# Two graph layers over a dense adjacency with residuals and layer norms

A Trainium2 kernel in raw Bass, and a series of changes to it. Each change is traced through the code, then its result is given.

The sync engine loads weights, constants and `xT`, then streams `adj_chunks` through a 16-slot `ring`, forwards for the first layer and backwards, 16 chunks at a time, for the second. The tensor engine folds the weights, forms the x products for `y`, `g` and `z`, and then runs two loops of 8 blocks, each accumulating 32 chunks into `agg` and turning `agg_sb` into row tiles in `tiles_ps`. Scalar copies `agg` to `agg_sb`, takes squares and square roots, and stores the output; vector adds the residuals, completes the degrees, refines the inverse roots and scales the rows. Order between engines, and where needed inside vector, comes only from semaphore counts such as `chunk_used`, `agg_copied`, `tiles_done`, `rows_mixed` and `dve_step`.

## The reference

~~~python
import numpy as np
import jax
import jax.numpy as jnp
def _softmax(x, axis=-1):
    return jax.nn.softmax(x, axis=axis)
def _gelu(x):
    return jax.nn.gelu(x, approximate=True)
def _silu(x):
    return jax.nn.silu(x)
def _sigmoid(x):
    return jax.nn.sigmoid(x)
def _layernorm(x, axis=-1, eps=1e-05):
    m = jnp.mean(x, axis=axis, keepdims=True)
    v = jnp.var(x, axis=axis, keepdims=True)
    return (x - m) / jnp.sqrt(v + eps)
def _scatter_add(tgt, idx, src, axis=0):
    return tgt.at[idx].add(src)
def _segment_sum(src, seg, n):
    return jax.ops.segment_sum(src, seg, n)
kernel_name = 'mk_adj_resnorm_d2_adj_r2_d65467'
def setup_inputs(seed: int=0):
    np.random.seed(seed)
    _w = jnp.asarray
    def _rec_inputs():
        import jax
        import jax.numpy as jnp
        _gk = jax.random.key(seed)
        x = -0.000929 + 1 * jax.random.normal(jax.random.fold_in(_gk, 1), (8192, 64), jnp.float32)
        _a = jax.random.bernoulli(jax.random.fold_in(_gk, 2), 0.000976562, (8192, 8192))
        _a = jnp.logical_or(_a, jnp.swapaxes(_a, -1, -2))
        _a = jnp.logical_or(_a, jnp.eye(8192, dtype=bool))
        _af = _a.astype(jnp.float32)
        _af = _af * jax.random.uniform(jax.random.fold_in(_gk, 3), (8192, 8192), jnp.float32, 0.05, 1)
        adj = _af
        return (x, adj)
    x, adj = _rec_inputs()
    def _L0_gnn_setup():
        import jax, jax.numpy as jnp
        import numpy as np
        N = 8192
        IN_C = 64
        OUT_C = 64
        key = jax.random.key(seed)
        k1, k2, k3 = jax.random.split(key, 3)
        x = jax.random.normal(k1, (N, IN_C), dtype=jnp.float32)
        adj = jax.random.uniform(k2, (N, N), dtype=jnp.float32)
        scale = jnp.sqrt(6.0 / (IN_C + OUT_C))
        weight = jax.random.uniform(k3, (IN_C, OUT_C), dtype=jnp.float32, minval=-scale, maxval=scale)
        return {'x': x, 'adj': adj, 'weight': weight}
    _L0_gnn_all = _L0_gnn_setup()
    _L0_gnn_in = {k: v for k, v in _L0_gnn_all.items() if k in ('weight',)}
    del _L0_gnn_all
    def _L1_gnn_setup():
        import jax, jax.numpy as jnp
        import numpy as np
        N = 8192
        IN_C = 64
        OUT_C = 64
        key = jax.random.key(seed)
        k1, k2, k3 = jax.random.split(key, 3)
        g_data = jax.random.normal(k1, (N, IN_C), dtype=jnp.float32)
        g_adj = jax.random.uniform(k2, (N, N), dtype=jnp.float32)
        bound = 1.44 * np.sqrt(6.0 / (IN_C + OUT_C))
        W = jax.random.uniform(k3, (IN_C, OUT_C), dtype=jnp.float32, minval=-bound, maxval=bound)
        return {'g_data': g_data, 'g_adj': g_adj, 'W': W}
    _L1_gnn_all = _L1_gnn_setup()
    _L1_gnn_in = {k: v for k, v in _L1_gnn_all.items() if k in ('W',)}
    del _L1_gnn_all
    return {'x': x, 'adj': adj, 'L0_gnn_weight': _L0_gnn_in['weight'], 'L1_gnn_W': _L1_gnn_in['W']}
def reference(x, adj, L0_gnn_weight, L1_gnn_W):
    import jax
    import jax.numpy as jnp
    def _L0_gnn_ref(x, adj, weight):
        import jax, jax.numpy as jnp
        import numpy as np
        N = 8192
        IN_C = 64
        OUT_C = 64
        agg = adj @ x
        return agg @ weight
    def _L1_gnn_ref(g_data, g_adj, W):
        import jax, jax.numpy as jnp
        import numpy as np
        N = 8192
        IN_C = 64
        OUT_C = 64
        n = g_adj.shape[0]
        a = g_adj + jnp.eye(n, dtype=g_adj.dtype)
        deg = a.sum(axis=1)
        dinv = jnp.where(deg > 0, deg ** (-0.5), 0.0)
        a_norm = dinv[:, None] * a * dinv[None, :]
        out = a_norm @ g_data
        out = out @ W
        return out
    x = _layernorm(x + _L0_gnn_ref(x, adj, L0_gnn_weight), axis=-1)
    x = _layernorm(x + _L1_gnn_ref(x, adj, L1_gnn_W), axis=-1)
    return x
_drawn_inputs = setup_inputs
def setup_inputs(seed=0):
    import zlib
    import numpy as np
    out = dict(_drawn_inputs(seed))
    spreads = {}
    factors = {}
    for name, (base, spread) in spreads.items():
        noise = np.random.default_rng([zlib.crc32(name.encode()), seed]).standard_normal(out[name].shape)
        drawn = base * np.exp(spread * noise) if base else spread * noise
        out[name] = jnp.asarray(drawn.astype(out[name].dtype))
    for name, factor in factors.items():
        out[name] = (out[name] * factor).astype(out[name].dtype)
    return out
~~~

## The kernel

This version passes the check below.

~~~python
from contextlib import ExitStack
import concourse.bass as bass
from concourse import mybir
F32 = mybir.dt.float32
ALU = mybir.AluOpType
ACT = mybir.ActivationFunctionType
AX_X = mybir.AxisListType.X
P = 128
EPS = 1e-5
TINY = 1.1754944e-38
CHUNK_TILES = 2
RING = 16
COLS = 512
BLOCK = 2 * COLS
GROUP = 4
def two_layers(nc, adj_chunks, xT_halves, weights, consts, out):
    n_chunks = adj_chunks.shape[0]
    D = weights.shape[1] // 3
    N = 2 * xT_halves.shape[1]
    BLOCKS = N // BLOCK
    TILES = N // P
    BT = BLOCK // P
    HT = BT // 2
    CHUNKS = TILES // CHUNK_TILES
    HALVES = n_chunks // RING
    GROUPS = TILES // GROUP
    assert 2 * D == P and CHUNKS == 2 * RING and HALVES == 2 * BLOCKS
    with ExitStack() as ctx:
        def sb(name, shape):
            return ctx.enter_context(nc.sbuf_tensor(name, shape, F32))
        def psum(name, shape):
            return ctx.enter_context(nc.psum_tensor(name, shape, F32))
        def sem(name):
            return ctx.enter_context(nc.semaphore(name))
        ring = sb("ring", [P, RING, CHUNK_TILES, BLOCK])
        xT = sb("xT", [P, N // 2])
        w_sb = sb("w_sb", [P, 3 * D])
        c_sb = sb("c_sb", [P, 4 * D])
        w1c = sb("w1c", [P, D])
        from_x = sb("from_x", [P, 3 * D])
        from_agg = sb("from_agg", [P, 2 * D])
        y = sb("y", [P, TILES, D])
        g = sb("g", [P, TILES, D])
        z = sb("z", [P, TILES, D])
        dinv = sb("dinv", [P, TILES])
        agg_sb = sb("agg_sb", [P, COLS])
        mixed = sb("mixed", [P, BT, D])
        squares = sb("squares", [P, BT, D])
        out_sb = sb("out_sb", [P, BT, D])
        sums = sb("sums", [P, BT])
        stat = sb("stat", [P, 2 * BT])
        root = sb("root", [P, 2 * BT])
        rs = sb("rs", [P, 2 * BT])
        ra = sb("ra", [P, 2 * BT])
        rb = sb("rb", [P, 2 * BT])
        mask = sb("mask", [P, BT])
        gain = sb("gain", [P, BT])
        cent, ident = c_sb[:, 0:D], c_sb[:, D:2 * D]
        expand, expandT = c_sb[:, 2 * D:3 * D], c_sb[:, 3 * D:4 * D]
        w0T, w1T = w_sb[:, 0:D], w_sb[:, D:2 * D]
        agg = psum("agg", [P, COLS])
        tiles_ps = psum("tiles_ps", [P, BT, P])
        x_ps = psum("x_ps", [P, 2, GROUP, 4 * D])
        deg_ps = x_ps[:, :, 0, 0:HT]
        weights_loaded = sem("weights_loaded")
        x_loaded = sem("x_loaded")
        chunk_loaded = [sem(f"chunk_loaded{s}") for s in range(RING)]
        chunk_used = sem("chunk_used")
        folds_done = sem("folds_done")
        folds_copied = sem("folds_copied")
        consts_copied = sem("consts_copied")
        y_ones = sem("y_ones")
        x_products = sem("x_products")
        x_copied = [sem(f"x_copied_by_{e}") for e in ("scalar", "vector")]
        agg_copied = sem("agg_copied")
        tiles_done = sem("tiles_done")
        rows_mixed = sem("rows_mixed")
        squared = sem("squared")
        stat_ready = sem("stat_ready")
        rooted = sem("rooted")
        z_ready = sem("z_ready")
        out_ready = sem("out_ready")
        out_stored = sem("out_stored")
        dve_step = sem("dve_step")
        block = ctx.enter_context(nc.Block())
        @block.sync
        def _(sp):
            sp.dma_start(w_sb[:], weights).then_inc(weights_loaded, 16)
            sp.dma_start(c_sb[:], consts).then_inc(weights_loaded, 16)
            sp.dma_start(xT[:], xT_halves).then_inc(x_loaded, 16)
            for s in range(RING):
                sp.dma_start(ring[:, s], adj_chunks[s]).then_inc(chunk_loaded[s], 16)
            with sp.Fori(1, HALVES) as m:
                for s in range(RING):
                    sp.wait_ge(chunk_used, RING * m + (s + 1 - RING))
                    sp.dma_start(ring[:, s], adj_chunks[bass.ds(RING * m + s, 1)].squeeze(0)
                                 ).then_inc(chunk_loaded[s], 16)
            with sp.Fori(0, HALVES - 1) as q:
                first = sp.snap(q * -RING + (HALVES - 2) * RING)
                for s in range(RING):
                    sp.wait_ge(chunk_used, RING * q + (RING * HALVES + s + 1))
                    sp.dma_start(ring[:, s],
                                 adj_chunks[bass.ds(first + s, 1)].squeeze(0)
                                 ).then_inc(chunk_loaded[s], 16)
        @block.tensor
        def _(pe):
            def add_chunk(stationary, half, s, first, last):
                for k in range(CHUNK_TILES):
                    t = (half * RING + s) * CHUNK_TILES + k
                    for a in range(2):
                        mm = pe.matmul(agg[D * a:D * a + D, :], stationary[:, t, :],
                                       ring[:, s, k, COLS * a:COLS * a + COLS],
                                       start=first and k == 0, stop=last and k == CHUNK_TILES - 1)
                return mm
            pe.wait_ge(weights_loaded, 32)
            for a in range(2):
                lo, hi = D * a, D * a + D
                pe.matmul(agg[lo:hi, 0:D], w0T[lo:hi], cent[lo:hi], start=True, stop=True)
                mm = pe.matmul(agg[lo:hi, D:2 * D], w1T[lo:hi], cent[lo:hi], start=True, stop=True)
            mm.then_inc(folds_done, 1)
            pe.wait_ge(folds_copied, 1)
            for a in range(2):
                lo, hi = D * a, D * a + D
                pe.matmul(agg[lo:hi, 2 * D:3 * D], cent[lo:hi], w1c[lo:hi], start=True, stop=True)
                mm = pe.matmul(agg[lo:hi, 3 * D:4 * D], expandT[lo:hi], w1c[lo:hi],
                               start=True, stop=True)
            mm.then_inc(folds_done, 1)
            pe.wait_ge(folds_copied, 2)
            pe.wait_ge(consts_copied, 1)
            pe.wait_ge(x_loaded, 16)
            for q in range(GROUPS):
                if q >= 2:
                    pe.wait_ge(x_copied[q % 2], q // 2)
                for k in range(GROUP):
                    a, col = divmod((q * GROUP + k) * P, N // 2)
                    mm = pe.matmul(x_ps[:, q % 2, k, 0:3 * D], xT[D * a:D * a + D, col:col + P],
                                   from_x[D * a:D * a + D, :], start=True, stop=True)
                mm.then_inc(x_products, 1)
            for reader in x_copied:
                pe.wait_ge(reader, GROUPS // 2)
            with pe.Fori(0, BLOCKS) as b:
                for c in range(CHUNKS):
                    half, s = divmod(c, RING)
                    pe.wait_ge(chunk_loaded[s], 32 * b + 16 * (half + 1))
                    add_chunk(y, half, s, c == 0, c == CHUNKS - 1).then_inc(chunk_used, 1)
                pe.wait_ge(agg_copied, b + 1)
                for t in range(BT):
                    a, q = divmod(t, HT)
                    part = agg_sb[D * a:D * a + D, q * P:(q + 1) * P]
                    pe.matmul(tiles_ps[:, t, :], part, from_agg[D * a:D * a + D, :],
                              start=True, stop=True)
                    mm = pe.matmul(deg_ps[:, a, q:q + 1], part, ident[D * a:D * a + D, D - 1:D],
                                   start=True, stop=True)
                mm.then_inc(tiles_done, 1)
            with pe.Fori(0, BLOCKS) as b:
                pe.wait_ge(z_ready, BLOCKS - 1)
                for c in range(CHUNKS):
                    half, s = 1 - c // RING, c % RING
                    if c * CHUNK_TILES == TILES // 2 - BT:
                        pe.wait_ge(z_ready, BLOCKS)
                    pe.wait_ge(chunk_loaded[s], 32 * b + 16 * (HALVES + c // RING))
                    add_chunk(z, half, s, c == 0, c == CHUNKS - 1).then_inc(chunk_used, 1)
                pe.wait_ge(agg_copied, b + (BLOCKS + 1))
                for t in range(BT):
                    a, q = divmod(t, HT)
                    mm = pe.matmul(tiles_ps[:, t, 0:D],
                                   agg_sb[D * a:D * a + D, q * P:(q + 1) * P],
                                   ident[D * a:D * a + D, :], start=True, stop=True)
                mm.then_inc(tiles_done, 1)
        @block.scalar
        def _(act):
            act.wait_ge(weights_loaded, 32)
            nc.scalar.copy(from_x[:, D:2 * D], cent)
            nc.scalar.copy(from_agg[:, 0:D], expand).then_inc(consts_copied, 1)
            for q in range(0, GROUPS, 2):
                act.wait_ge(x_products, q + 1)
                rows = slice(q * GROUP, (q + 1) * GROUP)
                nc.scalar.copy(y[:, rows, 0:D - 1], x_ps[:, 0, :, 0:D - 1])
                nc.scalar.copy(g[:, rows, :], x_ps[:, 0, :, D:2 * D])
                nc.scalar.copy(z[:, rows, :], x_ps[:, 0, :, 2 * D:3 * D]).then_inc(x_copied[0], 1)
            with act.Fori(0, BLOCKS) as b:
                act.wait_ge(chunk_used, CHUNKS * b + CHUNKS)
                nc.scalar.copy(agg_sb[:], agg[:]).then_inc(agg_copied, 1)
                act.wait_ge(rows_mixed, b + 1)
                nc.scalar.activation(squares[:], g[:, bass.ds(BT * b, BT), :], ACT.Square
                                     ).then_inc(squared, 1)
                act.wait_ge(stat_ready, b + 1)
                nc.scalar.activation(root[:], stat[:], ACT.Sqrt).then_inc(rooted, 1)
            with act.Fori(0, BLOCKS) as b:
                act.wait_ge(chunk_used, CHUNKS * b + CHUNKS * (BLOCKS + 1))
                nc.scalar.copy(agg_sb[:], agg[:]).then_inc(agg_copied, 1)
                act.wait_ge(rows_mixed, b + (BLOCKS + 1))
                nc.scalar.activation(squares[:], mixed[:], ACT.Square).then_inc(squared, 1)
                act.wait_ge(stat_ready, b + (BLOCKS + 1))
                nc.scalar.activation(root[:, 0:BT], stat[:, 0:BT], ACT.Sqrt).then_inc(rooted, 1)
                act.wait_ge(out_ready, b + 1)
                act.dma_start(out[bass.ds(b * -1 + (BLOCKS - 1), 1)].squeeze(0), out_sb[:]
                              ).then_inc(out_stored, 16)
                act.wait_ge(out_stored, 16 * b + 16)
        @block.vector
        def _(dve):
            v = nc.vector
            V1, V2 = 11, 8
            S2 = V1 * BLOCKS
            def inverse_root(n, at):
                v.reciprocal(rs[:, 0:n], root[:, 0:n]).then_inc(dve_step, 1)
                dve.wait_ge(dve_step, at + 1)
                v.tensor_tensor(ra[:, 0:n], stat[:, 0:n], rs[:, 0:n], ALU.mult).then_inc(dve_step, 1)
                dve.wait_ge(dve_step, at + 2)
                v.tensor_tensor(rb[:, 0:n], ra[:, 0:n], rs[:, 0:n], ALU.mult).then_inc(dve_step, 1)
                dve.wait_ge(dve_step, at + 3)
                v.tensor_scalar(ra[:, 0:n], rb[:, 0:n], -0.5, 1.5, ALU.mult, ALU.add
                                ).then_inc(dve_step, 1)
                dve.wait_ge(dve_step, at + 4)
                v.tensor_tensor(rb[:, 0:n], ra[:, 0:n], rs[:, 0:n], ALU.mult).then_inc(dve_step, 1)
                dve.wait_ge(dve_step, at + 5)
            def over_features(column):
                return column.unsqueeze(2).to_broadcast([P, BT, D])
            v.memset(y[:, :, D - 1:D], 1.0).then_inc(y_ones, 1)
            dve.wait_ge(folds_done, 1)
            v.tensor_copy(from_x[:, 0:D], agg[:, 0:D])
            v.tensor_copy(w1c[:], agg[:, D:2 * D]).then_inc(folds_copied, 1)
            dve.wait_ge(folds_done, 2)
            v.tensor_copy(from_x[:, 2 * D:3 * D], agg[:, 2 * D:3 * D])
            v.tensor_copy(from_agg[:, D:2 * D], agg[:, 3 * D:4 * D]).then_inc(folds_copied, 1)
            for q in range(1, GROUPS, 2):
                dve.wait_ge(x_products, q + 1)
                rows = slice(q * GROUP, (q + 1) * GROUP)
                v.tensor_copy(y[:, rows, 0:D - 1], x_ps[:, 1, :, 0:D - 1])
                v.tensor_copy(g[:, rows, :], x_ps[:, 1, :, D:2 * D])
                v.tensor_copy(z[:, rows, :], x_ps[:, 1, :, 2 * D:3 * D]).then_inc(x_copied[1], 1)
            for reader in x_copied:
                dve.wait_ge(reader, GROUPS // 2)
            with dve.Fori(0, BLOCKS) as b:
                gb = g[:, bass.ds(BT * b, BT), :]
                zb = z[:, bass.ds(BT * b, BT), :]
                deg = stat[:, BT:2 * BT]
                dve.wait_ge(tiles_done, b + 1)
                v.tensor_tensor(gb, tiles_ps[:, :, 0:D], gb, ALU.add).then_inc(rows_mixed, 1)
                v.tensor_scalar(mask[:].rearrange("p (a q) -> p a q", a=2), deg_ps, 1.0, None, ALU.add).then_inc(dve_step, 1)
                v.tensor_tensor(zb, tiles_ps[:, :, D:2 * D], zb, ALU.add)
                dve.wait_ge(dve_step, V1 * b + 1)
                v.tensor_scalar(deg, mask[:], TINY, None, ALU.max).then_inc(dve_step, 1)
                dve.wait_ge(dve_step, V1 * b + 2)
                v.tensor_scalar(mask[:], mask[:], 0.0, None, ALU.is_gt).then_inc(dve_step, 1)
                dve.wait_ge(squared, b + 1)
                v.reduce_sum(sums[:], squares[:], AX_X).then_inc(dve_step, 1)
                dve.wait_ge(dve_step, V1 * b + 4)
                v.tensor_scalar(stat[:, 0:BT], sums[:], 1.0 / D, EPS, ALU.mult, ALU.add
                                ).then_inc(stat_ready, 1)
                dve.wait_ge(rooted, b + 1)
                inverse_root(2 * BT, V1 * b + 4)
                v.tensor_tensor(dinv[:, bass.ds(BT * b, BT)], rb[:, BT:2 * BT], mask[:], ALU.mult
                                ).then_inc(dve_step, 1)
                v.tensor_tensor(gb, gb, over_features(rb[:, 0:BT]), ALU.mult)
                dve.wait_ge(dve_step, V1 * b + 10)
                v.tensor_tensor(gain[:], dinv[:, bass.ds(BT * b, BT)], rb[:, 0:BT], ALU.mult
                                ).then_inc(dve_step, 1)
                dve.wait_ge(dve_step, V1 * b + 11)
                v.tensor_tensor(zb, zb, over_features(gain[:]), ALU.mult).then_inc(z_ready, 1)
            dve.wait_ge(z_ready, BLOCKS)
            with dve.Fori(0, BLOCKS) as b:
                row_tile = dve.snap(b * -BT + (BLOCKS - 1) * BT)
                gb = g[:, bass.ds(row_tile, BT), :]
                zb = z[:, bass.ds(row_tile, BT), :]
                db = dinv[:, bass.ds(row_tile, BT)]
                dve.wait_ge(tiles_done, b + (BLOCKS + 1))
                v.tensor_tensor(mixed[:], tiles_ps[:, :, 0:D], zb, ALU.add).then_inc(dve_step, 1)
                dve.wait_ge(dve_step, V2 * b + (S2 + 1))
                v.tensor_tensor(mixed[:], mixed[:], over_features(db), ALU.mult
                                ).then_inc(dve_step, 1)
                dve.wait_ge(dve_step, V2 * b + (S2 + 2))
                v.tensor_tensor(mixed[:], mixed[:], gb, ALU.add).then_inc(rows_mixed, 1)
                dve.wait_ge(squared, b + (BLOCKS + 1))
                v.reduce_sum(sums[:], squares[:], AX_X).then_inc(dve_step, 1)
                dve.wait_ge(dve_step, V2 * b + (S2 + 3))
                v.tensor_scalar(stat[:, 0:BT], sums[:], 1.0 / D, EPS, ALU.mult, ALU.add
                                ).then_inc(stat_ready, 1)
                dve.wait_ge(rooted, b + (BLOCKS + 1))
                inverse_root(BT, V2 * b + (S2 + 3))
                v.tensor_tensor(out_sb[:], mixed[:], over_features(rb[:, 0:BT]), ALU.mult
                                ).then_inc(out_ready, 1)
def kernel(x, adj, L0_gnn_weight, L1_gnn_W):
    import numpy as np
    import concourse.bacc as bacc
    from concourse.bass_utils import run_bass_kernel_spmd
    N, D = x.shape
    blocks, chunks = N // BLOCK, N // P // CHUNK_TILES
    both_halves = lambda a: np.ascontiguousarray(np.concatenate([a, a], axis=0))
    adj = np.asarray(adj).reshape(blocks, BLOCK, chunks, CHUNK_TILES, P)
    adj_chunks = np.ascontiguousarray(adj.transpose(0, 2, 4, 3, 1)).reshape(
        blocks * chunks, P, CHUNK_TILES, BLOCK)
    xT = np.asarray(x).T
    xT_halves = np.concatenate([xT[:, :N // 2], xT[:, N // 2:]], axis=0)
    w0, w1 = np.asarray(L0_gnn_weight), np.asarray(L1_gnn_W)
    weights = both_halves(np.concatenate([w0.T, w1.T, w1], axis=1))
    expand = np.eye(D, dtype=np.float32)
    expand[:, D - 1] = -1.0
    expand[D - 1, :] = 0.0
    ident = np.eye(D, dtype=np.float32)
    cent = ident - np.float32(1.0 / D)
    consts = both_halves(np.concatenate([cent, ident, expand, expand.T], axis=1))
    arrays = {"adj_chunks": adj_chunks, "xT_halves": np.ascontiguousarray(xT_halves),
              "weights": weights, "consts": consts}
    nc = bacc.Bacc("TRN2", target_bir_lowering=False, num_devices=1)
    args = [nc.dram_tensor(name, a.shape, F32, kind="ExternalInput").ap()
            for name, a in arrays.items()]
    out = nc.dram_tensor("out", (blocks, P, BLOCK // P, D), F32, kind="ExternalOutput").ap()
    two_layers(nc, *args, out)
    r = run_bass_kernel_spmd(nc, [arrays], core_ids=[0])
    got = r.results[0]["out"].reshape(blocks, P, BLOCK // P, D)
    return np.ascontiguousarray(got.transpose(0, 2, 1, 3)).reshape(N, D)
~~~

## The check

Each version is built for the chip and then run in the instruction-level simulator with its race detector on. The run must end, and the outputs must be finite and agree with the reference within bounds. A version can fail by a data race (a PSUM bank conflict among them), a semaphore race, a deadlock, NaN or inf, wrong values, a read of memory that it has not written, or a refusal by the build. The simulator fills memory that was never written with NaN and refuses most reads of bytes that still belong to an earlier tile.

## Change 1, to the kernel above

~~~diff
--- before.py
+++ after.py
@@ -74,6 +74,7 @@
         x_copied = [sem(f"x_copied_by_{e}") for e in ("scalar", "vector")]
         agg_copied = sem("agg_copied")
         tiles_done = sem("tiles_done")
+        tiles_read = sem("tiles_read")
         rows_mixed = sem("rows_mixed")
         squared = sem("squared")
         stat_ready = sem("stat_ready")
@@ -144,6 +145,7 @@
                     pe.wait_ge(chunk_loaded[s], 32 * b + 16 * (half + 1))
                     add_chunk(y, half, s, c == 0, c == CHUNKS - 1).then_inc(chunk_used, 1)
                 pe.wait_ge(agg_copied, b + 1)
+                pe.wait_ge(tiles_read, b)
                 for t in range(BT):
                     a, q = divmod(t, HT)
                     part = agg_sb[D * a:D * a + D, q * P:(q + 1) * P]
@@ -161,6 +163,7 @@
                     pe.wait_ge(chunk_loaded[s], 32 * b + 16 * (HALVES + c // RING))
                     add_chunk(z, half, s, c == 0, c == CHUNKS - 1).then_inc(chunk_used, 1)
                 pe.wait_ge(agg_copied, b + (BLOCKS + 1))
+                pe.wait_ge(tiles_read, b + BLOCKS)
                 for t in range(BT):
                     a, q = divmod(t, HT)
                     mm = pe.matmul(tiles_ps[:, t, 0:D],
@@ -180,6 +183,7 @@
                 nc.scalar.copy(z[:, rows, :], x_ps[:, 0, :, 2 * D:3 * D]).then_inc(x_copied[0], 1)
             with act.Fori(0, BLOCKS) as b:
                 act.wait_ge(chunk_used, CHUNKS * b + CHUNKS)
+                act.wait_ge(tiles_done, b)
                 nc.scalar.copy(agg_sb[:], agg[:]).then_inc(agg_copied, 1)
                 act.wait_ge(rows_mixed, b + 1)
                 nc.scalar.activation(squares[:], g[:, bass.ds(BT * b, BT), :], ACT.Square
@@ -188,6 +192,7 @@
                 nc.scalar.activation(root[:], stat[:], ACT.Sqrt).then_inc(rooted, 1)
             with act.Fori(0, BLOCKS) as b:
                 act.wait_ge(chunk_used, CHUNKS * b + CHUNKS * (BLOCKS + 1))
+                act.wait_ge(tiles_done, b + BLOCKS)
                 nc.scalar.copy(agg_sb[:], agg[:]).then_inc(agg_copied, 1)
                 act.wait_ge(rows_mixed, b + (BLOCKS + 1))
                 nc.scalar.activation(squares[:], mixed[:], ACT.Square).then_inc(squared, 1)
@@ -196,11 +201,11 @@
                 act.wait_ge(out_ready, b + 1)
                 act.dma_start(out[bass.ds(b * -1 + (BLOCKS - 1), 1)].squeeze(0), out_sb[:]
                               ).then_inc(out_stored, 16)
-                act.wait_ge(out_stored, 16 * b + 16)
+            act.wait_ge(out_stored, 16 * BLOCKS)
         @block.vector
         def _(dve):
             v = nc.vector
-            V1, V2 = 11, 8
+            V1, V2 = 11, 10
             S2 = V1 * BLOCKS
             def inverse_root(n, at):
                 v.reciprocal(rs[:, 0:n], root[:, 0:n]).then_inc(dve_step, 1)
@@ -219,6 +224,7 @@
             v.memset(y[:, :, D - 1:D], 1.0).then_inc(y_ones, 1)
             dve.wait_ge(folds_done, 1)
             v.tensor_copy(from_x[:, 0:D], agg[:, 0:D])
+            dve.wait_ge(folds_copied, 1)
             v.tensor_copy(w1c[:], agg[:, D:2 * D]).then_inc(folds_copied, 1)
             dve.wait_ge(folds_done, 2)
             v.tensor_copy(from_x[:, 2 * D:3 * D], agg[:, 2 * D:3 * D])
@@ -238,7 +244,7 @@
                 dve.wait_ge(tiles_done, b + 1)
                 v.tensor_tensor(gb, tiles_ps[:, :, 0:D], gb, ALU.add).then_inc(rows_mixed, 1)
                 v.tensor_scalar(mask[:].rearrange("p (a q) -> p a q", a=2), deg_ps, 1.0, None, ALU.add).then_inc(dve_step, 1)
-                v.tensor_tensor(zb, tiles_ps[:, :, D:2 * D], zb, ALU.add)
+                v.tensor_tensor(zb, tiles_ps[:, :, D:2 * D], zb, ALU.add).then_inc(tiles_read, 1)
                 dve.wait_ge(dve_step, V1 * b + 1)
                 v.tensor_scalar(deg, mask[:], TINY, None, ALU.max).then_inc(dve_step, 1)
                 dve.wait_ge(dve_step, V1 * b + 2)
@@ -265,19 +271,20 @@
                 zb = z[:, bass.ds(row_tile, BT), :]
                 db = dinv[:, bass.ds(row_tile, BT)]
                 dve.wait_ge(tiles_done, b + (BLOCKS + 1))
-                v.tensor_tensor(mixed[:], tiles_ps[:, :, 0:D], zb, ALU.add).then_inc(dve_step, 1)
-                dve.wait_ge(dve_step, V2 * b + (S2 + 1))
+                v.tensor_tensor(mixed[:], tiles_ps[:, :, 0:D], zb, ALU.add).then_inc(tiles_read, 1)
+                dve.wait_ge(tiles_read, b + (BLOCKS + 1))
                 v.tensor_tensor(mixed[:], mixed[:], over_features(db), ALU.mult
                                 ).then_inc(dve_step, 1)
-                dve.wait_ge(dve_step, V2 * b + (S2 + 2))
+                dve.wait_ge(dve_step, V2 * b + (S2 + 1))
                 v.tensor_tensor(mixed[:], mixed[:], gb, ALU.add).then_inc(rows_mixed, 1)
                 dve.wait_ge(squared, b + (BLOCKS + 1))
                 v.reduce_sum(sums[:], squares[:], AX_X).then_inc(dve_step, 1)
-                dve.wait_ge(dve_step, V2 * b + (S2 + 3))
+                dve.wait_ge(dve_step, V2 * b + (S2 + 2))
                 v.tensor_scalar(stat[:, 0:BT], sums[:], 1.0 / D, EPS, ALU.mult, ALU.add
                                 ).then_inc(stat_ready, 1)
                 dve.wait_ge(rooted, b + (BLOCKS + 1))
-                inverse_root(BT, V2 * b + (S2 + 3))
+                inverse_root(BT, V2 * b + (S2 + 2))
+                dve.wait_ge(out_stored, 16 * b)
                 v.tensor_tensor(out_sb[:], mixed[:], over_features(rb[:, 0:BT]), ALU.mult
                                 ).then_inc(out_ready, 1)
 def kernel(x, adj, L0_gnn_weight, L1_gnn_W):
~~~

The change adds a semaphore `tiles_read` and several waits, moves the wait for the output store from scalar to vector, and renumbers the second vector loop's `dve_step` targets. Two things are to be checked: whether the first `dve.wait_ge(folds_copied, 1)` can be met by an increment that does not come after it, and whether `V2` equals the number of `dve_step` increments in one pass of that loop.

`folds_copied` starts at 0. Its only increments sit on two vector copies, `v.tensor_copy(w1c[:], agg[:, D:2 * D])` and `v.tensor_copy(from_agg[:, D:2 * D], agg[:, 3 * D:4 * D])`. The new `dve.wait_ge(folds_copied, 1)` stands on the same engine ahead of both, and the copy before it, into `from_x[:, 0:D]`, carries no increment. Vector holds at value 0 with both increments behind its own wait.

The tensor engine raises `folds_done` to 1 and stops at `pe.wait_ge(folds_copied, 1)`. It issues no x products, so scalar stops at `act.wait_ge(x_products, q + 1)`, needing 1. Sync, with 16 slots filled, stops at `chunk_used`, needing 1. Those three engines wait on vector, and vector waits on itself.

The second vector loop makes 7 `dve_step` increments per pass: the `over_features(db)` multiply, `reduce_sum` and five in `inverse_root`. `V2` is 10, so its second pass would ask for 99 with 96 counted. That second fault lies in code that is never reached.

Verdict: it deadlocks.

Result: the version deadlocked.

~~~text
DeadlockException: Deadlock detected!
simulate(): machine quiescent with 45 timeline(s) still parked — deadlock:
  core 0 I-1000: parked on DeviceAcquire { device: Engine { engine: DVE, component: WAIT_STAGE }, role: OTHER, parts: DeviceParts { mask: 65535, mode: 0 } }
  core 0 I-1001: parked on DeviceAcquire { device: Engine { engine: DVE, component: WAIT_STAGE }, role: OTHER, parts: DeviceParts { mask: 65535, mode: 0 } }
  core 0 I-1003: parked on DeviceAcquire { device: Engine { engine: DVE, component: WAIT_STAGE }, role: OTHER, parts: DeviceParts { mask: 65535, mode: 0 } }
  core 0 I-1004: parked on DeviceAcquire { device: Engine { engine: DVE, component: WAIT_STAGE }, role: OTHER, parts: DeviceParts { mask: 65535, mode: 0 } }
[cut]
~~~

## Change 2, to the kernel above

~~~diff
--- before.py
+++ after.py
@@ -74,6 +74,7 @@
         x_copied = [sem(f"x_copied_by_{e}") for e in ("scalar", "vector")]
         agg_copied = sem("agg_copied")
         tiles_done = sem("tiles_done")
+        tiles_read = sem("tiles_read")
         rows_mixed = sem("rows_mixed")
         squared = sem("squared")
         stat_ready = sem("stat_ready")
@@ -133,7 +134,7 @@
                     pe.wait_ge(x_copied[q % 2], q // 2)
                 for k in range(GROUP):
                     a, col = divmod((q * GROUP + k) * P, N // 2)
-                    mm = pe.matmul(x_ps[:, q % 2, k, 0:3 * D], xT[D * a:D * a + D, col:col + P],
+                    mm = pe.matmul(x_ps[q % 2][:, k, 0:3 * D], xT[D * a:D * a + D, col:col + P],
                                    from_x[D * a:D * a + D, :], start=True, stop=True)
                 mm.then_inc(x_products, 1)
             for reader in x_copied:
@@ -144,6 +145,7 @@
                     pe.wait_ge(chunk_loaded[s], 32 * b + 16 * (half + 1))
                     add_chunk(y, half, s, c == 0, c == CHUNKS - 1).then_inc(chunk_used, 1)
                 pe.wait_ge(agg_copied, b + 1)
+                pe.wait_ge(tiles_read, b)
                 for t in range(BT):
                     a, q = divmod(t, HT)
                     part = agg_sb[D * a:D * a + D, q * P:(q + 1) * P]
@@ -161,6 +163,7 @@
                     pe.wait_ge(chunk_loaded[s], 32 * b + 16 * (HALVES + c // RING))
                     add_chunk(z, half, s, c == 0, c == CHUNKS - 1).then_inc(chunk_used, 1)
                 pe.wait_ge(agg_copied, b + (BLOCKS + 1))
+                pe.wait_ge(tiles_read, b + BLOCKS)
                 for t in range(BT):
                     a, q = divmod(t, HT)
                     mm = pe.matmul(tiles_ps[:, t, 0:D],
@@ -180,6 +183,7 @@
                 nc.scalar.copy(z[:, rows, :], x_ps[:, 0, :, 2 * D:3 * D]).then_inc(x_copied[0], 1)
             with act.Fori(0, BLOCKS) as b:
                 act.wait_ge(chunk_used, CHUNKS * b + CHUNKS)
+                act.wait_ge(tiles_done, b)
                 nc.scalar.copy(agg_sb[:], agg[:]).then_inc(agg_copied, 1)
                 act.wait_ge(rows_mixed, b + 1)
                 nc.scalar.activation(squares[:], g[:, bass.ds(BT * b, BT), :], ACT.Square
@@ -188,6 +192,7 @@
                 nc.scalar.activation(root[:], stat[:], ACT.Sqrt).then_inc(rooted, 1)
             with act.Fori(0, BLOCKS) as b:
                 act.wait_ge(chunk_used, CHUNKS * b + CHUNKS * (BLOCKS + 1))
+                act.wait_ge(tiles_done, b + BLOCKS)
                 nc.scalar.copy(agg_sb[:], agg[:]).then_inc(agg_copied, 1)
                 act.wait_ge(rows_mixed, b + (BLOCKS + 1))
                 nc.scalar.activation(squares[:], mixed[:], ACT.Square).then_inc(squared, 1)
@@ -196,11 +201,11 @@
                 act.wait_ge(out_ready, b + 1)
                 act.dma_start(out[bass.ds(b * -1 + (BLOCKS - 1), 1)].squeeze(0), out_sb[:]
                               ).then_inc(out_stored, 16)
-                act.wait_ge(out_stored, 16 * b + 16)
+            act.wait_ge(out_stored, 16 * BLOCKS)
         @block.vector
         def _(dve):
             v = nc.vector
-            V1, V2 = 11, 8
+            V1, V2 = 11, 7
             S2 = V1 * BLOCKS
             def inverse_root(n, at):
                 v.reciprocal(rs[:, 0:n], root[:, 0:n]).then_inc(dve_step, 1)
@@ -238,7 +243,7 @@
                 dve.wait_ge(tiles_done, b + 1)
                 v.tensor_tensor(gb, tiles_ps[:, :, 0:D], gb, ALU.add).then_inc(rows_mixed, 1)
                 v.tensor_scalar(mask[:].rearrange("p (a q) -> p a q", a=2), deg_ps, 1.0, None, ALU.add).then_inc(dve_step, 1)
-                v.tensor_tensor(zb, tiles_ps[:, :, D:2 * D], zb, ALU.add)
+                v.tensor_tensor(zb, tiles_ps[:, :, D:2 * D], zb, ALU.add).then_inc(tiles_read, 1)
                 dve.wait_ge(dve_step, V1 * b + 1)
                 v.tensor_scalar(deg, mask[:], TINY, None, ALU.max).then_inc(dve_step, 1)
                 dve.wait_ge(dve_step, V1 * b + 2)
@@ -265,19 +270,20 @@
                 zb = z[:, bass.ds(row_tile, BT), :]
                 db = dinv[:, bass.ds(row_tile, BT)]
                 dve.wait_ge(tiles_done, b + (BLOCKS + 1))
-                v.tensor_tensor(mixed[:], tiles_ps[:, :, 0:D], zb, ALU.add).then_inc(dve_step, 1)
-                dve.wait_ge(dve_step, V2 * b + (S2 + 1))
+                v.tensor_tensor(mixed[:], tiles_ps[:, :, 0:D], zb, ALU.add).then_inc(tiles_read, 1)
+                dve.wait_ge(tiles_read, b + (BLOCKS + 1))
                 v.tensor_tensor(mixed[:], mixed[:], over_features(db), ALU.mult
                                 ).then_inc(dve_step, 1)
-                dve.wait_ge(dve_step, V2 * b + (S2 + 2))
+                dve.wait_ge(dve_step, V2 * b + (S2 + 1))
                 v.tensor_tensor(mixed[:], mixed[:], gb, ALU.add).then_inc(rows_mixed, 1)
                 dve.wait_ge(squared, b + (BLOCKS + 1))
                 v.reduce_sum(sums[:], squares[:], AX_X).then_inc(dve_step, 1)
-                dve.wait_ge(dve_step, V2 * b + (S2 + 3))
+                dve.wait_ge(dve_step, V2 * b + (S2 + 2))
                 v.tensor_scalar(stat[:, 0:BT], sums[:], 1.0 / D, EPS, ALU.mult, ALU.add
                                 ).then_inc(stat_ready, 1)
                 dve.wait_ge(rooted, b + (BLOCKS + 1))
-                inverse_root(BT, V2 * b + (S2 + 3))
+                inverse_root(BT, V2 * b + (S2 + 2))
+                dve.wait_ge(out_stored, 16 * b)
                 v.tensor_tensor(out_sb[:], mixed[:], over_features(rb[:, 0:BT]), ALU.mult
                                 ).then_inc(out_ready, 1)
 def kernel(x, adj, L0_gnn_weight, L1_gnn_W):
~~~

The change adds `tiles_read` and `tiles_done` waits, moves the output-store wait to the vector engine, sets `V2` to 7, and rewrites the index of `x_ps` in the x-product matmul. Two things are to be checked: whether `x_ps[q % 2][:, k, 0:3 * D]` selects the intended buffer over all partitions of `x_ps` as declared, and whether `V2` and the `dve_step` targets match the increments made.

`x_ps = psum("x_ps", [P, 2, GROUP, 4 * D])` is one tensor of shape [128, 2, 4, 256], and the diff leaves that line alone. Indexing is NumPy-like, so `x_ps[q % 2]` fixes the first dimension, the partitions, at 0 or 1 and leaves [2, 4, 256]. `[:, k, 0:3 * D]` then gives [2, 192]. The stationary operand `xT[D * a:D * a + D, col:col + P]` is [64, 128] and the moving operand `from_x[D * a:D * a + D, :]` is [64, 192]. A matmul computes `lhsT.T @ rhs`, so this product is [128, 192], while the output view offers 2 rows. The buffer dimension has been taken for the partition dimension.

In the second vector loop `dve_step` rises once at the `over_features(db)` multiply, once at `reduce_sum` and five times in `inverse_root`: 7, equal to `V2`. The targets `S2 + 1`, `S2 + 2` and `S2 + 3` to `S2 + 7` follow those increments one by one, so the counts hold.

The x-product matmul at `q = 0` already has an output that cannot hold its 128 rows, so the kernel cannot be built.

Verdict: the build refuses it.

Result: the version was refused by the build.

~~~text
AssertionError: matmul output partition dimension mismatch: expected 128 (lhsT free dimension), but got 2
  line 315, in kernel: two_layers(nc, *args, out)
  line 106, in two_layers: @block.tensor
  line 137, in _: mm = pe.matmul(x_ps[q % 2][:, k, 0:3 * D], xT[D * a:D * a + D, col:col + P],
~~~

## Change 3, to the kernel above

~~~diff
--- before.py
+++ after.py
@@ -74,6 +74,7 @@
         x_copied = [sem(f"x_copied_by_{e}") for e in ("scalar", "vector")]
         agg_copied = sem("agg_copied")
         tiles_done = sem("tiles_done")
+        tiles_read = sem("tiles_read")
         rows_mixed = sem("rows_mixed")
         squared = sem("squared")
         stat_ready = sem("stat_ready")
@@ -144,6 +145,7 @@
                     pe.wait_ge(chunk_loaded[s], 32 * b + 16 * (half + 1))
                     add_chunk(y, half, s, c == 0, c == CHUNKS - 1).then_inc(chunk_used, 1)
                 pe.wait_ge(agg_copied, b + 1)
+                pe.wait_ge(tiles_read, b)
                 for t in range(BT):
                     a, q = divmod(t, HT)
                     part = agg_sb[D * a:D * a + D, q * P:(q + 1) * P]
@@ -161,6 +163,7 @@
                     pe.wait_ge(chunk_loaded[s], 32 * b + 16 * (HALVES + c // RING))
                     add_chunk(z, half, s, c == 0, c == CHUNKS - 1).then_inc(chunk_used, 1)
                 pe.wait_ge(agg_copied, b + (BLOCKS + 1))
+                pe.wait_ge(tiles_read, b + BLOCKS)
                 for t in range(BT):
                     a, q = divmod(t, HT)
                     mm = pe.matmul(tiles_ps[:, t, 0:D],
@@ -180,6 +183,7 @@
                 nc.scalar.copy(z[:, rows, :], x_ps[:, 0, :, 2 * D:3 * D]).then_inc(x_copied[0], 1)
             with act.Fori(0, BLOCKS) as b:
                 act.wait_ge(chunk_used, CHUNKS * b + CHUNKS)
+                act.wait_ge(tiles_done, b)
                 nc.scalar.copy(agg_sb[:], agg[:]).then_inc(agg_copied, 1)
                 act.wait_ge(rows_mixed, b + 1)
                 nc.scalar.activation(squares[:], g[:, bass.ds(BT * b, BT), :], ACT.Square
@@ -200,7 +204,7 @@
         @block.vector
         def _(dve):
             v = nc.vector
-            V1, V2 = 11, 8
+            V1, V2 = 11, 7
             S2 = V1 * BLOCKS
             def inverse_root(n, at):
                 v.reciprocal(rs[:, 0:n], root[:, 0:n]).then_inc(dve_step, 1)
@@ -238,7 +242,7 @@
                 dve.wait_ge(tiles_done, b + 1)
                 v.tensor_tensor(gb, tiles_ps[:, :, 0:D], gb, ALU.add).then_inc(rows_mixed, 1)
                 v.tensor_scalar(mask[:].rearrange("p (a q) -> p a q", a=2), deg_ps, 1.0, None, ALU.add).then_inc(dve_step, 1)
-                v.tensor_tensor(zb, tiles_ps[:, :, D:2 * D], zb, ALU.add)
+                v.tensor_tensor(zb, tiles_ps[:, :, D:2 * D], zb, ALU.add).then_inc(tiles_read, 1)
                 dve.wait_ge(dve_step, V1 * b + 1)
                 v.tensor_scalar(deg, mask[:], TINY, None, ALU.max).then_inc(dve_step, 1)
                 dve.wait_ge(dve_step, V1 * b + 2)
@@ -265,19 +269,20 @@
                 zb = z[:, bass.ds(row_tile, BT), :]
                 db = dinv[:, bass.ds(row_tile, BT)]
                 dve.wait_ge(tiles_done, b + (BLOCKS + 1))
-                v.tensor_tensor(mixed[:], tiles_ps[:, :, 0:D], zb, ALU.add).then_inc(dve_step, 1)
-                dve.wait_ge(dve_step, V2 * b + (S2 + 1))
+                v.tensor_tensor(mixed[:], tiles_ps[:, :, 0:D], zb, ALU.add).then_inc(tiles_read, 1)
+                dve.wait_ge(tiles_read, b + (BLOCKS + 1))
                 v.tensor_tensor(mixed[:], mixed[:], over_features(db), ALU.mult
                                 ).then_inc(dve_step, 1)
-                dve.wait_ge(dve_step, V2 * b + (S2 + 2))
+                dve.wait_ge(dve_step, V2 * b + (S2 + 1))
                 v.tensor_tensor(mixed[:], mixed[:], gb, ALU.add).then_inc(rows_mixed, 1)
                 dve.wait_ge(squared, b + (BLOCKS + 1))
                 v.reduce_sum(sums[:], squares[:], AX_X).then_inc(dve_step, 1)
-                dve.wait_ge(dve_step, V2 * b + (S2 + 3))
+                dve.wait_ge(dve_step, V2 * b + (S2 + 2))
                 v.tensor_scalar(stat[:, 0:BT], sums[:], 1.0 / D, EPS, ALU.mult, ALU.add
                                 ).then_inc(stat_ready, 1)
                 dve.wait_ge(rooted, b + (BLOCKS + 1))
-                inverse_root(BT, V2 * b + (S2 + 3))
+                inverse_root(BT, V2 * b + (S2 + 2))
+                dve.wait_ge(out_stored, 16 * b)
                 v.tensor_tensor(out_sb[:], mixed[:], over_features(rb[:, 0:BT]), ALU.mult
                                 ).then_inc(out_ready, 1)
 def kernel(x, adj, L0_gnn_weight, L1_gnn_W):
~~~

The change counts vector reads of `tiles_ps` in a new semaphore `tiles_read`, adds waits on it, `tiles_done` and `out_stored`, and renumbers the second vector loop's `dve_step` targets. Two things are to be checked: whether `V2` and the targets match the `dve_step` increments of each pass, and whether `agg_sb` in the second scalar loop is rewritten only after the matmuls have read it.

The first vector loop still makes 11 `dve_step` increments per pass, so `S2` is 88. In the second loop the add into `mixed` now raises `tiles_read`. `dve_step` rises at the `over_features(db)` multiply, at `reduce_sum` and five times in `inverse_root`: 7, equal to `V2`. The waits ask for 89, 90 and 91 to 95 in pass 0, each just after its increment, and 7 more in every later pass. `tiles_read` is 8 after the first loop, so `b + (BLOCKS + 1)` is met by the same pass's add.

The second scalar loop writes `agg_sb` with no `tiles_done` wait of its own. Before the next copy, scalar passes `act.wait_ge(rows_mixed, b + (BLOCKS + 1))`. Vector raises that count only after `dve.wait_ge(tiles_done, b + (BLOCKS + 1))`, and `tiles_done` sits on the last matmul reading `agg_sb`. The Trainium skill's page "TensorE: Matmul & The Clock Gate" states that matmuls complete in program order, so every earlier read has ended. For pass 0, the first loop's last wait for `rows_mixed` of 8 does the same.

Verdict: it passes the check.

Result: the version passed the check.

## Change 4, on top of change 3

~~~diff
--- before.py
+++ after.py
@@ -60,18 +60,18 @@
         w0T, w1T = w_sb[:, 0:D], w_sb[:, D:2 * D]
         agg = psum("agg", [P, COLS])
         tiles_ps = psum("tiles_ps", [P, BT, P])
-        x_ps = psum("x_ps", [P, 2, GROUP, 4 * D])
-        deg_ps = x_ps[:, :, 0, 0:HT]
+        deg_ps = psum("deg_ps", [P, COLS])
+        x_ps = [psum(f"x_ps{i}", [P, GROUP, 4 * D]) for i in range(2)]
         weights_loaded = sem("weights_loaded")
         x_loaded = sem("x_loaded")
         chunk_loaded = [sem(f"chunk_loaded{s}") for s in range(RING)]
         chunk_used = sem("chunk_used")
         folds_done = sem("folds_done")
         folds_copied = sem("folds_copied")
-        consts_copied = sem("consts_copied")
         y_ones = sem("y_ones")
         x_products = sem("x_products")
-        x_copied = [sem(f"x_copied_by_{e}") for e in ("scalar", "vector")]
+        y_copied = sem("y_copied")
+        xc_copied = sem("xc_copied")
         agg_copied = sem("agg_copied")
         tiles_done = sem("tiles_done")
         tiles_read = sem("tiles_read")
@@ -127,18 +127,17 @@
                                start=True, stop=True)
             mm.then_inc(folds_done, 1)
             pe.wait_ge(folds_copied, 2)
-            pe.wait_ge(consts_copied, 1)
             pe.wait_ge(x_loaded, 16)
             for q in range(GROUPS):
                 if q >= 2:
-                    pe.wait_ge(x_copied[q % 2], q // 2)
+                    pe.wait_ge(y_copied, q - 1)
+                    pe.wait_ge(xc_copied, q - 1)
                 for k in range(GROUP):
                     a, col = divmod((q * GROUP + k) * P, N // 2)
-                    mm = pe.matmul(x_ps[:, q % 2, k, 0:3 * D], xT[D * a:D * a + D, col:col + P],
+                    mm = pe.matmul(x_ps[q % 2][:, k, 0:3 * D], xT[D * a:D * a + D, col:col + P],
                                    from_x[D * a:D * a + D, :], start=True, stop=True)
                 mm.then_inc(x_products, 1)
-            for reader in x_copied:
-                pe.wait_ge(reader, GROUPS // 2)
+            pe.wait_ge(y_copied, GROUPS)
             with pe.Fori(0, BLOCKS) as b:
                 for c in range(CHUNKS):
                     half, s = divmod(c, RING)
@@ -151,7 +150,7 @@
                     part = agg_sb[D * a:D * a + D, q * P:(q + 1) * P]
                     pe.matmul(tiles_ps[:, t, :], part, from_agg[D * a:D * a + D, :],
                               start=True, stop=True)
-                    mm = pe.matmul(deg_ps[:, a, q:q + 1], part, ident[D * a:D * a + D, D - 1:D],
+                    mm = pe.matmul(deg_ps[:, t:t + 1], part, ident[D * a:D * a + D, D - 1:D],
                                    start=True, stop=True)
                 mm.then_inc(tiles_done, 1)
             with pe.Fori(0, BLOCKS) as b:
@@ -174,13 +173,12 @@
         def _(act):
             act.wait_ge(weights_loaded, 32)
             nc.scalar.copy(from_x[:, D:2 * D], cent)
-            nc.scalar.copy(from_agg[:, 0:D], expand).then_inc(consts_copied, 1)
-            for q in range(0, GROUPS, 2):
+            nc.scalar.copy(from_agg[:, 0:D], expand).then_inc(folds_copied, 1)
+            for q in range(GROUPS):
                 act.wait_ge(x_products, q + 1)
                 rows = slice(q * GROUP, (q + 1) * GROUP)
-                nc.scalar.copy(y[:, rows, 0:D - 1], x_ps[:, 0, :, 0:D - 1])
-                nc.scalar.copy(g[:, rows, :], x_ps[:, 0, :, D:2 * D])
-                nc.scalar.copy(z[:, rows, :], x_ps[:, 0, :, 2 * D:3 * D]).then_inc(x_copied[0], 1)
+                nc.scalar.copy(g[:, rows, :], x_ps[q % 2][:, :, D:2 * D])
+                nc.scalar.copy(z[:, rows, :], x_ps[q % 2][:, :, 2 * D:3 * D]).then_inc(xc_copied, 1)
             with act.Fori(0, BLOCKS) as b:
                 act.wait_ge(chunk_used, CHUNKS * b + CHUNKS)
                 act.wait_ge(tiles_done, b)
@@ -192,6 +190,7 @@
                 nc.scalar.activation(root[:], stat[:], ACT.Sqrt).then_inc(rooted, 1)
             with act.Fori(0, BLOCKS) as b:
                 act.wait_ge(chunk_used, CHUNKS * b + CHUNKS * (BLOCKS + 1))
+                act.wait_ge(tiles_done, b + BLOCKS)
                 nc.scalar.copy(agg_sb[:], agg[:]).then_inc(agg_copied, 1)
                 act.wait_ge(rows_mixed, b + (BLOCKS + 1))
                 nc.scalar.activation(squares[:], mixed[:], ACT.Square).then_inc(squared, 1)
@@ -200,7 +199,7 @@
                 act.wait_ge(out_ready, b + 1)
                 act.dma_start(out[bass.ds(b * -1 + (BLOCKS - 1), 1)].squeeze(0), out_sb[:]
                               ).then_inc(out_stored, 16)
-                act.wait_ge(out_stored, 16 * b + 16)
+            act.wait_ge(out_stored, 16 * BLOCKS)
         @block.vector
         def _(dve):
             v = nc.vector
@@ -223,25 +222,23 @@
             v.memset(y[:, :, D - 1:D], 1.0).then_inc(y_ones, 1)
             dve.wait_ge(folds_done, 1)
             v.tensor_copy(from_x[:, 0:D], agg[:, 0:D])
+            dve.wait_ge(folds_copied, 1)
             v.tensor_copy(w1c[:], agg[:, D:2 * D]).then_inc(folds_copied, 1)
             dve.wait_ge(folds_done, 2)
             v.tensor_copy(from_x[:, 2 * D:3 * D], agg[:, 2 * D:3 * D])
             v.tensor_copy(from_agg[:, D:2 * D], agg[:, 3 * D:4 * D]).then_inc(folds_copied, 1)
-            for q in range(1, GROUPS, 2):
+            for q in range(GROUPS):
                 dve.wait_ge(x_products, q + 1)
-                rows = slice(q * GROUP, (q + 1) * GROUP)
-                v.tensor_copy(y[:, rows, 0:D - 1], x_ps[:, 1, :, 0:D - 1])
-                v.tensor_copy(g[:, rows, :], x_ps[:, 1, :, D:2 * D])
-                v.tensor_copy(z[:, rows, :], x_ps[:, 1, :, 2 * D:3 * D]).then_inc(x_copied[1], 1)
-            for reader in x_copied:
-                dve.wait_ge(reader, GROUPS // 2)
+                v.tensor_copy(y[:, q * GROUP:(q + 1) * GROUP, 0:D - 1], x_ps[q % 2][:, :, 0:D - 1]
+                              ).then_inc(y_copied, 1)
+            dve.wait_ge(xc_copied, GROUPS)
             with dve.Fori(0, BLOCKS) as b:
                 gb = g[:, bass.ds(BT * b, BT), :]
                 zb = z[:, bass.ds(BT * b, BT), :]
                 deg = stat[:, BT:2 * BT]
                 dve.wait_ge(tiles_done, b + 1)
                 v.tensor_tensor(gb, tiles_ps[:, :, 0:D], gb, ALU.add).then_inc(rows_mixed, 1)
-                v.tensor_scalar(mask[:].rearrange("p (a q) -> p a q", a=2), deg_ps, 1.0, None, ALU.add).then_inc(dve_step, 1)
+                v.tensor_scalar(mask[:], deg_ps[:, 0:BT], 1.0, None, ALU.add).then_inc(dve_step, 1)
                 v.tensor_tensor(zb, tiles_ps[:, :, D:2 * D], zb, ALU.add).then_inc(tiles_read, 1)
                 dve.wait_ge(dve_step, V1 * b + 1)
                 v.tensor_scalar(deg, mask[:], TINY, None, ALU.max).then_inc(dve_step, 1)
~~~

The change gives `deg_ps` its own PSUM tensor, splits `x_ps` in two, divides its copies by column between scalar and vector, and merges `consts_copied` into `folds_copied`. Two things are to be checked: whether each `folds_copied` target in the tensor engine implies that the buffers read next are written, and whether `y_copied` and `xc_copied` hold back every rewrite of `x_ps` until both readers finish.

`folds_copied` now has three increments: scalar's copy into `from_agg[:, 0:D]`, then vector's copies into `w1c` and `from_agg[:, D:2 * D]`. Vector's new `dve.wait_ge(folds_copied, 1)` stands before its `w1c` copy, so the first increment is always scalar's, and scalar needs only `weights_loaded`. The tensor engine's `pe.wait_ge(folds_copied, 1)` is met by that same increment. Its next matmul, `pe.matmul(agg[lo:hi, 2 * D:3 * D], cent[lo:hi], w1c[lo:hi], start=True, stop=True)`, is released by the very count that lets vector begin writing `w1c`. Nothing puts the write before the read, and `w1c` has no other writer.

A second fault follows: `pe.wait_ge(folds_copied, 2)` is met by the `w1c` copy, before vector's copies into `from_x[:, 2 * D:3 * D]` and `from_agg[:, D:2 * D]` are counted. The tensor engine comes to the `w1c` matmuls earlier.

For the x products, both counters rise once per group, and group `q` waits for `q - 1` on each. That covers group `q - 2`, the last user of its buffer, so those rewrites are held back. The read of unwritten `w1c` remains.

Verdict: it reads memory that it has not written, or goes out of bounds.

Result: the version read memory that it had not written, or went out of bounds.

~~~text
RuntimeError: Attempt to read data for sbuf tensor w1c (id: 10) accessed memory that's uninitialized
~~~

## Change 5, on top of change 3

~~~diff
--- before.py
+++ after.py
@@ -183,7 +183,6 @@
                 nc.scalar.copy(z[:, rows, :], x_ps[:, 0, :, 2 * D:3 * D]).then_inc(x_copied[0], 1)
             with act.Fori(0, BLOCKS) as b:
                 act.wait_ge(chunk_used, CHUNKS * b + CHUNKS)
-                act.wait_ge(tiles_done, b)
                 nc.scalar.copy(agg_sb[:], agg[:]).then_inc(agg_copied, 1)
                 act.wait_ge(rows_mixed, b + 1)
                 nc.scalar.activation(squares[:], g[:, bass.ds(BT * b, BT), :], ACT.Square
@@ -192,6 +191,7 @@
                 nc.scalar.activation(root[:], stat[:], ACT.Sqrt).then_inc(rooted, 1)
             with act.Fori(0, BLOCKS) as b:
                 act.wait_ge(chunk_used, CHUNKS * b + CHUNKS * (BLOCKS + 1))
+                act.wait_ge(tiles_done, b + BLOCKS)
                 nc.scalar.copy(agg_sb[:], agg[:]).then_inc(agg_copied, 1)
                 act.wait_ge(rows_mixed, b + (BLOCKS + 1))
                 nc.scalar.activation(squares[:], mixed[:], ACT.Square).then_inc(squared, 1)
@@ -200,7 +200,7 @@
                 act.wait_ge(out_ready, b + 1)
                 act.dma_start(out[bass.ds(b * -1 + (BLOCKS - 1), 1)].squeeze(0), out_sb[:]
                               ).then_inc(out_stored, 16)
-                act.wait_ge(out_stored, 16 * b + 16)
+            act.wait_ge(out_stored, 16 * BLOCKS)
         @block.vector
         def _(dve):
             v = nc.vector
~~~

The change removes the `tiles_done` wait from the first scalar loop, adds one to the second, and moves the scalar wait on `out_stored` past that loop. Two things are to be checked: whether the first loop's remaining waits order each rewrite of `agg_sb` after the matmuls that read it, and whether `out_sb` is rewritten only after the previous store has completed.

In the first scalar loop, pass `b` copies `agg` into `agg_sb` and then passes `act.wait_ge(rows_mixed, b + 1)` before the next pass can copy again. Vector raises `rows_mixed` on its add into `gb`, behind `dve.wait_ge(tiles_done, b + 1)`. The tensor engine attaches `tiles_done` to the last matmul of the block that reads `agg_sb`, and matmuls complete in program order. The rewrite in pass `b + 1` therefore follows all 16 matmuls of block `b`, and pass 0 has no earlier reader. In the second loop the added target `b + BLOCKS` counts blocks whose own copies all come earlier.

Vector writes `out_sb` after `dve.wait_ge(out_stored, 16 * b)`. Scalar issues store `b` only after `out_ready` reaches `b + 1`, which that write raises. One store at a time is in flight, so `16 * b` means the full counts of all earlier stores. The Trainium skill's page "DMA: Bandwidth & Descriptors" states that the full 16 means all data has landed. After the loop `16 * BLOCKS` is 128, the sum of eight stores.

Verdict: it passes the check.

Result: the version passed the check.
